# A change to a kernel

A Trainium2 kernel in Tile for eight cores. Each change is traced through the code before it is run; then its result is given, and at the end why.

## The inputs

From the reference program:

~~~python
kernel_name = 'mk_early_fusion_d1_tok_img1024_r4_e52a6f'
~~~

The reference program's inputs, by name, type and shape, before any split over the cores:

~~~text
x: bfloat16 [32, 3, 64, 64]
txt: bfloat16 [32, 128, 256]
L0_tok_W: bfloat16 [256, 768]
L0_tok_b: bfloat16 [256]
L0_tok_pos_emb: bfloat16 [16, 256]
L0_attn_time_decay: bfloat16 [256]
L0_attn_time_first: bfloat16 [256]
L0_attn_time_mix: bfloat16 [256]
L0_attn_Wk: bfloat16 [256, 256]
L0_attn_Wv: bfloat16 [256, 256]
L0_attn_Wr: bfloat16 [256, 256]
L0_attn_Wo: bfloat16 [256, 256]
L0_ffn_w_gate: bfloat16 [768, 256]
L0_ffn_w_up: bfloat16 [768, 256]
L0_ffn_w_down: bfloat16 [256, 768]
~~~

## The kernel

This version passes the check below.

~~~python
from concourse import mybir
from concourse.dve_ops import TENSOR_TENSOR_REDUCE_ADD_MAX, TENSOR_TENSOR_REDUCE_MULT_MAX
from concourse.libnrt import CoreAddress, get_dma_mask_from_physical, logical_to_physical_core_id
F32 = mybir.dt.float32
BF16 = mybir.dt.bfloat16
I16 = mybir.dt.int16
U16 = mybir.dt.uint16
I32 = mybir.dt.int32
ACT = mybir.ActivationFunctionType
ALU = mybir.AluOpType
AX = mybir.AxisListType
ENG = mybir.EngineType
ALL = ("core_a", "core_b", "hbm")
GROUPS = [list(range(8))]
QMAX = 32767.0
NP = [128, 128, 128, 128, 64]
CHIP = 8
ARMS = 256
def input_shard_spec():
    return {
        "x": (ALL, None, None, None),
        "txt": (ALL, None, None),
        "L0_ffn_w_gate": (ALL, None),
        "L0_ffn_w_up": (ALL, None),
        "L0_ffn_w_down": (ALL, None),
    }
def kernel(tc, ins, outs):
    with tc.sbuf_pool(name="sb", bufs=1) as sb, tc.psum_pool(name="ps", bufs=1) as ps:
        with tc.manual_schedule(engines={ENG.PE, ENG.Activation, ENG.DVE, ENG.Pool, ENG.SP}):
            body(tc, ins, outs[0], sb, ps)
def body(tc, ins, out, sb, ps):
    nc = tc.nc
    V, S, G, T = nc.vector, nc.scalar, nc.gpsimd, nc.tensor
    x, txt = ins["x"], ins["txt"]
    def pair_f(n, bank):
        return ps.tile([128, 2, 512], F32, name=n, offset=bank * 2048)
    def bank_f(n, bank):
        return ps.tile([128, 512], F32, name=n, offset=bank * 2048)
    def bank_bf(n, bank):
        return ps.tile([128, 1024], BF16, name=n, offset=bank * 2048)
    wev = sb.tile([128, 8, 576], BF16, name="wev")
    evx = sb.tile([1, 8, 1], F32, name="evx")
    evf = sb.tile([1, 8, 4], F32, name="evf")
    fev = [sb.tile([128 if i < 4 else 64, 8, 256], BF16, name=f"fev{i}") for i in range(5)]
    txt_sb = sb.tile([128, 4, 256], BF16, name="txt_sb")
    x_sb = sb.tile([48, 1024], BF16, name="x_sb")
    wt_sb = sb.tile([128, 2, 768], BF16, name="wt_sb")
    pos_sb = sb.tile([16, 256], BF16, name="pos_sb")
    bias_sb = sb.tile([1, 256], BF16, name="bias_sb")
    par_sb = sb.tile([6, 128], BF16, name="par_sb")
    wa_sb = sb.tile([128, 4, 2, 256], BF16, name="wa_sb")
    wf_sb = sb.tile([128, 768], BF16, name="wf_sb")
    def load(dst, src):
        nc.sync.dma_start(out=dst, in_=src)
    def load_wa(i, n):
        load(wa_sb[:, i], ins[n][:, :].rearrange("(a p) c -> p a c", p=128))
    id_b = sb.tile([128, 128], BF16, name="id_b")
    G.memset(id_b[:], 0.0)
    G.affine_select(
        out=id_b[:], in_=id_b[:], compare_op=ALU.not_equal, fill=1.0, base=0,
        pattern=[[-1, 128]], channel_multiplier=1,
    )
    load(txt_sb[:], txt[:, :, :].rearrange("b p d -> p b d"))
    load(x_sb[:], x[:, :, :, :].rearrange("b c (y r) w -> (b c y) (r w)", r=16))
    load(wt_sb[:], ins["L0_tok_W"][:, :].rearrange("(a p) f -> p a f", p=128))
    for i, n in ((2, "L0_attn_time_mix"), (0, "L0_attn_time_decay"), (1, "L0_attn_time_first")):
        G.dma_start(out=par_sb[2 * i : 2 * i + 2, :], in_=ins[n][:].rearrange("(o p) -> o p", p=128))
    load_wa(0, "L0_attn_Wk")
    load(pos_sb[:], ins["L0_tok_pos_emb"][:, :])
    load(bias_sb[:], ins["L0_tok_b"][:].rearrange("(o d) -> o d", o=1))
    load_wa(1, "L0_attn_Wv")
    load_wa(2, "L0_attn_Wr")
    load(wf_sb[0:96, 0:256], ins["L0_ffn_w_gate"][:, :])
    load(wf_sb[0:96, 256:512], ins["L0_ffn_w_up"][:, :])
    load(wf_sb[96:128, :], ins["L0_ffn_w_down"][:, :])
    load_wa(3, "L0_attn_Wo")
    S.preload_act_table_set("natural_log_exp_and_others")
    def const(shape, dt, val, nm):
        t = sb.tile(shape, dt, name=nm)
        V.memset(t[:], val)
        return t
    ones_f = const([1, 128], F32, 1.0, "ones_f")
    ones_b = const([1, 64], BF16, 1.0, "ones_b")
    wz = const([128, 512], BF16, 0.0, "wz")
    def warm(nm, bank, n, rhs):
        pj = bank_f(f"warm_{nm}", bank)
        for _ in range(n):
            T.matmul(pj[:, 0 : rhs.shape[-1]], wz[:, 0:128], rhs, start=True, stop=True)
    warm("a", 7, 9, wz[:])
    epsk = const([128, 1], F32, 1e-16, "epsk")
    c60 = const([128, 1], F32, 60.0, "c60")
    c40 = const([128, 1], F32, 40.0, "c40")
    eps_sb = const([128, 1], F32, 1e-5, "eps_sb")
    xT = sb.tile([128, 2, 4, 145], BF16, name="xT")
    yk = sb.tile([128, 2, 4, 145], F32, name="yk")
    ykv = sb.tile([128, 2, 4, 145], F32, name="ykv")
    xn = sb.tile([128, 5, 256], F32, name="xn")
    xmx = const([128, 5], F32, 0.0, "xmx")
    for t in (xT, yk, ykv):
        V.memset(t[:, :, :, 0:1], 0.0)
    V.memset(wf_sb[0:96, 512:768], 0.0)
    id_f = sb.tile([128, 128], F32, name="id_f")
    G.tensor_copy(id_f[:], id_b[:])
    sel = sb.tile([16, 4, 16], BF16, name="sel")
    G.tensor_copy(sel[:], id_b[0:16, 0:16].unsqueeze(1).to_broadcast([16, 4, 16]))
    dec = sb.tile([128, 2, 4, 145], F32, name="dec")
    G.memset(dec[:], 1.0)
    G.memset(dec[:, :, :, 0:1], 0.0)
    class LN:
        def __init__(self, nm):
            self.mv = sb.tile([128, 5, 2], F32, name=f"mv_{nm}")
            self.st = sb.tile([128, 5, 6], F32, name=f"st_{nm}")
            self.rs = sb.tile([128, 5], F32, name=f"rs_{nm}")
            self.nb = sb.tile([128, 5], F32, name=f"nb_{nm}")
        def stats(self, i, ap):
            V.bn_stats(self.st[0 : NP[i], i, :], ap)
        def aggr(self, i):
            V.bn_aggr(self.mv[0 : NP[i], i, :], self.st[0 : NP[i], i, :])
        def rstd(self, a, b):
            n = NP[a]
            S.activation(self.rs[0:n, a:b], self.mv[0:n, a:b, 1], ACT.Ln, bias=eps_sb[0:n])
            S.activation(self.rs[0:n, a:b], self.rs[0:n, a:b], ACT.Exp, scale=-0.5)
        def nbias(self, a, b):
            n = NP[a]
            V.scalar_tensor_tensor(self.nb[0:n, a:b], self.mv[0:n, a:b, 0], -1.0, self.rs[0:n, a:b], ALU.mult, ALU.mult)
        def apply(self, eng, i, dst, ap):
            n = NP[i]
            if eng is S:
                S.activation(dst, ap, ACT.Identity, scale=self.rs[0:n, i : i + 1], bias=self.nb[0:n, i : i + 1])
            else:
                eng.tensor_scalar(dst, ap, self.rs[0:n, i : i + 1], self.nb[0:n, i : i + 1], ALU.mult, ALU.add)
    c7 = 1.0 / 7.0
    M = 12582912.0
    wmax = sb.tile([128, 24], F32, name="wmax")
    ws = sb.tile([128, 24], F32, name="ws")
    we = sb.tile([128, 24], F32, name="we")
    wd = sb.tile([128, 24], F32, name="wd")
    wr = sb.tile([128, 24], F32, name="wr")
    wq = sb.tile([128, 768], F32, name="wq")
    wqb = sb.tile([128, 768], BF16, name="wqb")
    def blk(t):
        return t[:].rearrange("p (n k) -> p n k", k=32)
    def bcol(t):
        return t[:].unsqueeze(2).to_broadcast([128, 24, 32])
    def dequant():
        V.tensor_reduce(wmax[:], blk(wf_sb), AX.X, ALU.max, apply_absolute_value=True)
        yield
        V.tensor_scalar_mul(ws[:], wmax[:], c7)
        yield
        for last in range(2):
            V.scalar_tensor_tensor(we[:], ws[:], 8.0, wmax[:], ALU.mult, ALU.subtract)
            yield
            V.tensor_tensor(we[:], ws[:], we[:], ALU.subtract)
            yield
            if not last:
                V.scalar_tensor_tensor(ws[:], we[:], c7, ws[:], ALU.mult, ALU.add)
                yield
        V.scalar_tensor_tensor(wd[:], wmax[:], -0.5714285714 * 2.0**-24, we[:], ALU.mult, ALU.is_gt)
        V.tensor_scalar_max(ws[:], ws[:], 1e-12)
        yield
        V.tensor_scalar(wd[:], wd[:], -(2.0**-15), 1.0, ALU.mult, ALU.add)
        V.reciprocal(wr[:], ws[:])
        yield
        V.tensor_tensor(wr[:], wr[:], wd[:], ALU.mult)
        yield
        V.tensor_tensor(blk(wq), blk(wf_sb), bcol(wr), ALU.mult)
        yield
        V.tensor_scalar(wq[:], wq[:], 192.0, M - 192.0, ALU.add, ALU.add)
        yield
        V.scalar_tensor_tensor(blk(wqb), blk(wq), -M, bcol(ws), ALU.add, ALU.mult)
    deq = dequant()
    ln1 = LN("a")
    xh = sb.tile([128, 5, 256], BF16, name="xh")
    for b in range(4):
        ln1.stats(b, txt_sb[:, b, :])
        if b:
            ln1.aggr(b - 1)
    xr = sb.tile([48, 4, 256], BF16, name="xr")
    V.tensor_copy(
        xr[:].rearrange("p n (y q) -> p n y q", q=16), x_sb[:].rearrange("p (y n q) -> p n y q", n=4, q=16)
    )
    ln1.aggr(3)
    ln1.rstd(0, 4)
    pxp = bank_bf("pxp", 6)
    for h in range(2):
        for nx in range(4):
            q = (h * 4 + nx) * 48
            T.transpose(pxp[:, q : q + 48], xr[:, nx, h * 128 : h * 128 + 128], id_b[0:48, 0:48])
    ptw = [bank_bf(f"ptw{h}", h) for h in range(2)]
    for half in range(2):
        for k in range(3):
            f = half * 3 + k
            for a in range(2):
                T.transpose(ptw[half][:, k * 256 + a * 128 : k * 256 + a * 128 + 128], wt_sb[:, a, f * 128 : f * 128 + 128], id_b[:])
    pp = bank_bf("pp", 5)
    T.transpose(pp[:, 0:6], par_sb[:], id_b[0:6, 0:6])
    def pta_transposes(c):
        pt = bank_bf(f"pta{c}", 2 + c)
        for i in range(3):
            for a in range(2):
                T.transpose(pt[:, i * 256 + a * 128 : i * 256 + a * 128 + 128], wa_sb[:, i, a, c * 128 : c * 128 + 128], id_b[:])
        return pt[:, 0:768].rearrange("p (i o) -> p i o", i=3)
    pT = sb.tile([128, 6, 64], BF16, name="pT")
    for c in range(3):
        for h in range(2):
            V.tensor_copy(
                pT[:, 2 * c + h, :].rearrange("p (b y n) -> p b y n", b=4, y=4),
                pxp[:, h * 192 : h * 192 + 192].rearrange("p (n b c y) -> p c b y n", n=4, b=4, c=3)[:, c],
            )
        if c == 0:
            ln1.nbias(0, 4)
    wtT = sb.tile([128, 6, 256], BF16, name="wtT")
    S.copy(wtT[:, 0:3, :], ptw[0][:, 0:768].rearrange("p (k o) -> p k o", k=3))
    V.tensor_copy(wtT[:, 3:6, :], ptw[1][:, 0:768].rearrange("p (k o) -> p k o", k=3))
    ln1.apply(S, 0, xh[:, 0, :], txt_sb[:, 0, :])
    for b in (1, 2, 3):
        ln1.apply(G, b, xh[:, b, :], txt_sb[:, b, :])
    par = sb.tile([128, 6], F32, name="par")
    V.tensor_copy(par[:], pp[:, 0:6])
    next(deq)
    tm = par[:, 4:6]
    tm1 = sb.tile([128, 2], F32, name="tm1")
    V.tensor_scalar(tm1[:], tm, -1.0, 1.0, ALU.mult, ALU.add)
    next(deq)
    wm = sb.tile([128, 2, 2, 3, 256], BF16, name="wm")
    def img_matmul(dst, stop):
        for f in range(6):
            T.matmul(dst, pT[:, f], wtT[:, f, :], start=(f == 0), stop=False)
        T.matmul(dst, sel[:].rearrange("p b n -> p (b n)"), pos_sb[:], start=False, stop=False)
        T.matmul(dst, ones_b[:], bias_sb[:], start=False, stop=stop)
    pta0 = pta_transposes(0)
    ph_img = bank_f("ph_img", 4)[0:64, 0:256]
    img_matmul(ph_img, True)
    pta1 = pta_transposes(1)
    S.activation(wm[:, 0, 0], pta0, ACT.Copy, scale=tm[:, 0:1])
    V.tensor_scalar_mul(wm[:, 0, 1], pta0, tm1[:, 0:1])
    next(deq)
    dec2 = sb.tile([128, 2], F32, name="dec2")
    fw = sb.tile([128, 2], F32, name="fw")
    S.activation(dec2[:], par[:, 0:2], ACT.Exp)
    S.activation(fw[:], par[:, 2:4], ACT.Exp)
    S.activation(dec2[:], dec2[:], ACT.Exp, scale=-1.0)
    for o in range(2):
        G.tensor_scalar(dec[:, o], dec[:, o], dec2[:, o : o + 1], 1.0, ALU.mult, ALU.mult)
    pxt = [bank_bf(f"pxt{o}", 6 + o) for o in range(2)]
    for b in (0, 1, 2, 3):
        for o in range(2):
            T.transpose(pxt[o][:, b * 144 + 16 : b * 144 + 144], xh[:, b, o * 128 : o * 128 + 128], id_b[:])
    warm("b", 5, 8, wz[:])
    ln1.stats(4, ph_img)
    next(deq)
    ln1.aggr(4)
    next(deq)
    ln1.rstd(4, 5)
    V.tensor_scalar_mul(wm[:, 1, 1], pta1, tm1[:, 1:2])
    next(deq)
    ln1.nbias(4, 5)
    next(deq)
    V.tensor_scalar_mul(wm[:, 1, 0], pta1, tm[:, 1:2])
    next(deq)
    ln1.apply(S, 4, xh[0:64, 4, :], ph_img)
    for o in range(2):
        T.transpose(
            pxt[o][:, 0:576].rearrange("p (b t) -> p b t", b=4)[:, :, 0:16],
            xh[0:64, 4, o * 128 : o * 128 + 128], id_b[0:64, 0:64],
        )
    for o in range(2):
        (V.tensor_copy if o else S.copy)(xT[:, o, :, 1:145], pxt[o][:, 0:576].rearrange("p (b t) -> p b t", b=4))
    for _ in range(4):
        next(deq)
    gsb = sb.tile([128, 6, 576], F32, name="gsb")
    usb = sb.tile([128, 6, 576], F32, name="usb")
    def part(t, k):
        return t[:, 2 * k : 2 * k + 2, :].rearrange("p o (b t) -> p o b t", b=4)
    zk, den, er = part(gsb, 0), part(gsb, 1), part(gsb, 2)
    num, man, ex = part(usb, 0), part(usb, 1), part(usb, 2)
    sk = sb.tile([128, 2, 4, 145], F32, name="sk")
    skv = sb.tile([128, 2, 4, 145], F32, name="skv")
    rw = sb.tile([128, 2, 4, 144], BF16, name="rw")
    rwi = sb.tile([128, 2, 4, 16], BF16, name="rwi")
    def fl(ap):
        return ap.rearrange("p b t -> p (b t)")
    def bt(pt):
        return pt[:, :, 0:288].rearrange("p a (c t) -> p a c t", c=2)
    def b4(ap):
        return ap.rearrange("p (a c) t -> p a c t", a=2)
    def kvr(nm, i, o, bank):
        pt = pair_f(f"{nm}{o}", bank)
        for hf in range(2):
            for c in range(2):
                for s in range(2):
                    T.matmul(
                        pt[:, hf, 0:288], wm[:, c, s, i, o * 128 : o * 128 + 128],
                        xT[:, c, 2 * hf : 2 * hf + 2, 1 - s : 145 - s], start=(c == 0 and s == 0), stop=(c == 1 and s == 1),
                    )
        return pt
    def y_(o):
        return yk[:, o, :, 1:145]
    def yv_(o):
        return ykv[:, o, :, 1:145]
    def scan(dst, src, o):
        V.tensor_tensor_scan(fl(dst[:, o]), fl(dec[:, o]), fl(src[:, o]), 0.0, ALU.mult, ALU.add)
    def exp_min(dst, tmp, pt, o, sgn, cl):
        S.activation(b4(tmp[:, o]), bt(pt), ACT.Relu, scale=-sgn, bias=cl[:])
        S.activation(dst, tmp[:, o], ACT.Exp, scale=-1.0, bias=cl[:])
    def den_scale(o):
        S.activation(den[:, o], y_(o), ACT.Identity, scale=fw[:, o : o + 1], bias=epsk[:])
    def den_add(o):
        G.tensor_tensor(den[:, o], den[:, o], sk[:, o, :, 0:144], ALU.add)
    def split_bits(o):
        di, mi, ei = den[:, o].bitcast(I32), man[:, o].bitcast(I32), ex[:, o].bitcast(I32)
        V.tensor_scalar(mi, di, 0x007FFFFF, 0x3F800000, ALU.bitwise_and, ALU.bitwise_or)
        V.tensor_scalar(ei, di, 0x7F800000, 0x7F800000, ALU.bitwise_and, ALU.bitwise_xor)
    def sig_den(o):
        V.scalar_tensor_tensor(man[:, o], er[:, o], 1.0, man[:, o], ALU.add, ALU.mult)
        S.activation(man[:, o], man[:, o], ACT.Ln)
        S.activation(man[:, o], man[:, o], ACT.Exp, scale=-1.0)
    pk0 = kvr("pk", 0, 0, 0)
    pk1 = kvr("pk", 0, 1, 2)
    pv0 = kvr("pv", 1, 0, 4)
    exp_min(y_(0), zk, pk0, 0, 1.0, c60)
    den_scale(0)
    exp_min(y_(1), zk, pk1, 1, 1.0, c60)
    den_scale(1)
    for _ in deq:
        pass
    scan(sk, yk, 0)
    scan(sk, yk, 1)
    V.tensor_tensor(b4(yv_(0)), b4(y_(0)), bt(pv0), ALU.mult)
    den_add(0)
    den_add(1)
    pr0 = kvr("pr", 2, 0, 6)
    pv1 = kvr("pv", 1, 1, 0)
    pr1 = kvr("pr", 2, 1, 2)
    exp_min(er[:, 0], zk, pr0, 0, -1.0, c40)
    exp_min(er[:, 1], zk, pr1, 1, -1.0, c40)
    woT = sb.tile([128, 2, 256], BF16, name="woT")
    pto = bank_bf("pto", 4)
    for c in range(2):
        for a in range(2):
            T.transpose(pto[:, c * 256 + a * 128 : c * 256 + a * 128 + 128], wa_sb[:, 3, a, c * 128 : c * 128 + 128], id_b[:])
    S.activation(woT[:], pto[:, 0:512].rearrange("p (c o) -> p c o", c=2), ACT.Copy, scale=0.5)
    pw = bank_bf("pw", 5)
    for h in range(2):
        T.transpose(pw[:, h * 96 : h * 96 + 96], wqb[0:96, h * 128 : h * 128 + 128], id_b[0:96, 0:96])
        T.transpose(pw[:, 192 + h * 96 : 288 + h * 96], wqb[0:96, 256 + h * 128 : 384 + h * 128], id_b[0:96, 0:96])
    for c in range(6):
        T.transpose(pw[:, 384 + c * 32 : 416 + c * 32], wqb[96:128, c * 128 : c * 128 + 128], id_b[96:128, 96:128])
    wmine = sb.tile([128, 576], BF16, name="wmine")
    S.copy(wmine[:], pw[:, 0:576])
    split_bits(0)
    sig_den(0)
    S.activation(num[:, 0], yv_(0), ACT.Copy, scale=fw[:, 0:1])
    scan(skv, ykv, 0)
    V.tensor_tensor(b4(yv_(1)), b4(y_(1)), bt(pv1), ALU.mult)
    split_bits(1)
    sig_den(1)
    scan(skv, ykv, 1)
    G.tensor_tensor(man[:, 0], man[:, 0], ex[:, 0], ALU.mult)
    G.tensor_tensor(num[:, 0], num[:, 0], skv[:, 0, :, 0:144], ALU.add)
    G.tensor_tensor(rw[:, 0], num[:, 0], man[:, 0], ALU.mult)
    G.tensor_copy(rwi[:, 0], rw[:, 0, :, 0:16])
    V.tensor_tensor(man[:, 1], man[:, 1], ex[:, 1], ALU.mult)
    V.scalar_tensor_tensor(num[:, 1], yv_(1), fw[:, 1:2], skv[:, 1, :, 0:144], ALU.mult, ALU.add)
    V.tensor_tensor(rw[:, 1], num[:, 1], man[:, 1], ALU.mult)
    V.tensor_copy(rwi[:, 1], rw[:, 1, :, 0:16])
    with tc.collective(
        replica_groups=GROUPS, shared_outs=[wev[:], evx[:], evf[:]] + [f[:, 1:8, :] for f in fev], sems=9
    ) as cc:
        def bcast(k, dst, src, pat):
            inc = cc.remote_dma_broadcast_einops(dst, src, remote_sem=cc.sems[k], repeat=pat)
            cc.wait_inc(cc.sems[k], inc, acquire=[dst])
        bcast(0, wev[:], wmine[:], "R p f -> S p R f")
        wgu = sb.tile([128, 2, 2, 768], BF16, name="wgu")
        for t in range(2):
            for h in range(2):
                G.tensor_copy(
                    wgu[:, t, h, :].rearrange("p (r i) -> p r i", r=8),
                    wev[:, :, t * 192 + h * 96 : t * 192 + h * 96 + 96],
                )
        ln2 = LN("b")
        hm = sb.tile([128, 5, 256], F32, name="hm")
        hp = [bank_f(f"ph{i}", (2, 3, 6, 7, 1)[i])[0 : NP[i], 0:256] for i in range(5)]
        V.memset(ln2.mv[:], 1.0)
        def wo_half(i, o):
            lhs = rw[:, o, i, 16:144] if i < 4 else rwi[:, o].rearrange("p b n -> p (b n)")
            T.matmul(hp[i], lhs, woT[:, o, :], start=False, stop=(o == 1))
        for i in range(4):
            T.matmul(hp[i], id_b[:], txt_sb[:, i, :], start=True, stop=False)
        img_matmul(hp[4], False)
        warm("c", 0, 8, wz[:])
        for i in range(5):
            wo_half(i, 0)
        for i in range(5):
            wo_half(i, 1)
        def ln2_apply(a, b):
            ln2.rstd(a, b)
        def ln2_max(a, b):
            for j in range(a, b):
                V.tensor_reduce(xmx[0 : NP[j], j : j + 1], xn[0 : NP[j], j, :], AX.X, ALU.max, apply_absolute_value=True)
        ln2.stats(0, hp[0])
        ln2.stats(1, hp[1])
        ln2.aggr(0)
        ln2.aggr(1)
        ln2_apply(0, 2)
        ln2.stats(2, hp[2])
        ln2.stats(3, hp[3])
        ln2.nbias(0, 2)
        ln2.stats(4, hp[4])
        for i in (2, 3, 4):
            ln2.aggr(i)
        ln2.apply(S, 0, xn[:, 0, :], hp[0])
        ln2_apply(2, 5)
        ln2.apply(V, 1, xn[:, 1, :], hp[1])
        ln2_max(0, 1)
        ln2.nbias(2, 5)
        ln2.apply(S, 2, xn[:, 2, :], hp[2])
        ln2.apply(S, 4, xn[0:64, 4, :], hp[4])
        ln2.apply(V, 3, xn[:, 3, :], hp[3])
        ln2_max(1, 2)
        ln2_max(3, 4)
        ln2_max(2, 3)
        ln2_max(4, 5)
        xmax = sb.tile([128, 1], F32, name="xmax")
        V.tensor_reduce(xmax[:], xmx[:], AX.X, ALU.max)
        def chip_max(loc, k, nm, slot, ev, banks, between=None):
            pm = bank_f(f"cm_{nm}", banks[0])
            T.transpose(pm[0:k, 0:128], loc, id_f[:])
            mine = sb.tile([k, 1], F32, name=f"mine_{nm}")
            V.tensor_reduce(mine[:], pm[0:k, 0:128], AX.X, ALU.max)
            bcast(slot, ev[:], mine[:], "R p f -> S f R p")
            if between is not None:
                between()
            pq = bank_f(f"cq_{nm}", banks[1])
            T.matmul(pq[:, 0 : 8 * k], ones_f[:], ev[:].rearrange("o r k -> o (r k)"), start=True, stop=True)
            red = sb.tile([128, k], F32, name=f"red_{nm}")
            V.tensor_reduce(red[:], pq[:, 0 : 8 * k].rearrange("p (r k) -> p k r", r=8), AX.X, ALU.max)
            return red
        dum = sb.tile([128, 1], F32, name="dum")
        S.activation(dum[:], xmx[:, 4:5], ACT.Sigmoid)
        for i in range(5):
            S.copy(hm[0 : NP[i], i, :], hp[i])
        gx = chip_max(xmax[:], 1, "x", 1, evx, (5, 5), lambda: warm("x0", 0, 3, wz[:]))
        sx = sb.tile([128, 1], F32, name="sx")
        V.tensor_scalar(sx[:], gx[:], 1.0 / QMAX, 1e-12, ALU.mult, ALU.max)
        ix = sb.tile([128, 1], F32, name="ix")
        V.reciprocal(ix[:], sx[:])
        xi = sb.tile([128, 5, 256], I16, name="xi")
        xb = sb.tile([128, 5, 256], BF16, name="xb")
        pxt2 = [bank_bf(f"pxt2{o}", 4 + o) for o in range(2)]
        x2 = sb.tile([128, 2, 576], BF16, name="x2")
        for i in range(5):
            n = NP[i]
            if i == 0:
                warm("x1", 0, 3, wz[:])
            if i in (2, 4):
                S.activation(xi[0:n, i], xn[0:n, i], ACT.Copy, scale=ix[0:n])
            elif i == 3:
                G.tensor_scalar(xi[0:n, i], xn[0:n, i], ix[0:n], 1.0, ALU.mult, ALU.mult)
            else:
                V.tensor_scalar_mul(xi[0:n, i], xn[0:n, i], ix[0:n])
            V.tensor_copy(xb[0:n, i], xi[0:n, i])
            for o in range(2):
                T.transpose(pxt2[o][:, i * 128 : i * 128 + n], xb[0:n, i, o * 128 : o * 128 + 128], id_b[0:n, 0:n])
            if i in (0, 4):
                warm(f"x2{i}", 0, 1 if i == 0 else 3, wz[:, 0:256])
        S.copy(x2[:, 0, :], pxt2[0][:, 0:576])
        V.tensor_copy(x2[:, 1, :], pxt2[1][:, 0:576])
        def gu_matmul(pt, t, c):
            for hf in range(2):
                for h in range(2):
                    T.matmul(
                        pt[:, hf, 0:288], wgu[:, t, h, c * 128 : c * 128 + 128],
                        x2[:, h, hf * 288 : hf * 288 + 288], start=(h == 0), stop=(h == 1),
                    )
        ga = sb.tile([128, 6, 576], F32, name="ga")
        ua = sb.tile([128, 6, 576], F32, name="ua")
        sga = sb.tile([128, 3, 576], F32, name="sga")
        dm = [
            t[:].rearrange("p o b t -> p (o b t)")[:, j * 576 : j * 576 + 576] for t in (sk, skv) for j in range(2)
        ]
        mx = sb.tile([128, 4, 6], F32, name="mx")
        def a2(ap):
            return ap.rearrange("p (a t) -> p a t", a=2)
        def mulmax(out_, a, b, m):
            V.tensor_tensor_reduce(out=out_, in0=a, in1=b, scale=1.0, scalar=0.0, op0=ALU.mult, op1=ALU.max, accum_out=m)
        def absmax(q, c):
            V.tensor_reduce(mx[:, q, c : c + 1], (ga, ua)[q][:, c], AX.X, ALU.max)
        def pair_sub(q, c, j):
            t = (ga, ua)[q]
            G.tensor_tensor(dm[j], t[:, c - 1], t[:, c], ALU.subtract)
        def pair_relu(eng, j):
            if eng is S:
                S.activation(dm[j], dm[j], ACT.Relu)
            else:
                eng.tensor_scalar(dm[j], dm[j], 0.0, 1.0, ALU.max, ALU.mult)
        def pair_max(q, c, j):
            V.tensor_tensor_reduce(
                out=dm[j], in0=dm[j], in1=(ga, ua)[q][:, c], scale=1.0, scalar=0.0, op0=ALU.add, op1=ALU.max,
                accum_out=mx[:, q, c : c + 1],
            )
        V.memset(mx[:], 0.0)
        pus = {}
        def copy_u(c):
            S.activation(a2(usb[:, c]), pus[c][:, :, 0:288], ACT.Copy, scale=sx[:])
        for c in range(6):
            pg, pu = pair_f(f"pg{c}", 4 * (c % 2)), pair_f(f"pu{c}", 4 * (c % 2) + 2)
            s_ = sga[:, c % 3]
            if c >= 3:
                pus[c] = pu
            gu_matmul(pg, 0, c)
            gu_matmul(pu, 1, c)
            S.activation(a2(ga[:, c]), pg[:, :, 0:288], ACT.Abs, scale=sx[:])
            if c in (3, 5):
                pair_relu(S, c - 3)
            S.activation(a2(s_), pg[:, :, 0:288], ACT.Sigmoid, scale=sx[:])
            S.activation(a2(ua[:, c]), pu[:, :, 0:288], ACT.Abs, scale=sx[:])
            if c == 2:
                pair_sub(0, 2, 0)
                pair_sub(1, 2, 1)
                pair_relu(G, 1)
            if c == 4:
                copy_u(3)
                pair_sub(0, 4, 2)
                pair_sub(1, 4, 3)
            if c == 5:
                pair_relu(S, 3)
            if c in (0, 5):
                absmax(0, c)
            if c in (3, 5):
                pair_max(0, c - 1, c - 3)
            mulmax(s_, s_, ga[:, c], mx[:, 2, c : c + 1])
            if c == 4:
                pair_max(1, 2, 1)
            if c in (0, 5):
                absmax(1, c)
            mulmax(s_, s_, ua[:, c], mx[:, 3, c : c + 1])
        pair_max(1, 4, 3)
        mxl = sb.tile([128, 4], F32, name="mxl")
        V.tensor_reduce(mxl[:], mx[:], AX.X, ALU.max)
        def again(c):
            pus[c] = pair_f(f"pu{c}b", (2, 6)[c % 2])
            gu_matmul(pus[c], 1, c)
            copy_u(c)
        copy_u(4)
        copy_u(5)
        warm("u", 4, 5, wz[:])
        again(0)
        order = (4, 0, 1, 2, 3)
        def gate_tile(k):
            i = order[k]
            n = NP[i]
            pt = pair_f(f"pq{i}", (4, 2, 6)[k % 3])
            for c in range(6):
                for h in range(2):
                    T.matmul(
                        pt[:, c // 4, (c % 4) * 128 : (c % 4) * 128 + n], wgu[:, 0, h, c * 128 : c * 128 + 128],
                        x2[:, h, i * 128 : i * 128 + n], start=(h == 0), stop=(h == 1),
                    )
            return pt[:].rearrange("p a f -> p (a f)").rearrange("p (c t) -> p c t", t=128)[:, 0:6, 0:n]
        pgs = {}
        def first_tiles():
            again(1)
            again(2)
            pgs[0] = gate_tile(0)
        gm = chip_max(mxl[:], 4, "f", 2, evf, (0, 1), first_tiles)
        pgs[1] = gate_tile(1)
        pgs[2] = gate_tile(2)
        sc = sb.tile([128, 4], F32, name="sc")
        isc = sb.tile([128, 4], F32, name="isc")
        mm4 = sb.tile([128, 4], F32, name="mm4")
        V.tensor_scalar(sc[:], gm[:], 1.0 / QMAX, 1e-12, ALU.mult, ALU.max)
        V.reciprocal(isc[:], sc[:])
        V.tensor_scalar_mul(mm4[:, 0:1], isc[:, 0:1], sx[:])
        V.scalar_tensor_tensor(mm4[:, 2:3], sc[:, 0:1], 1.0 / 65536.0, isc[:, 2:3], ALU.mult, ALU.mult)
        V.scalar_tensor_tensor(mm4[:, 3:4], sc[:, 2:3], sc[:, 1:2], isc[:, 3:4], ALU.mult, ALU.mult)
        gq = sb.tile([128, 6, 576], I16, name="gq")
        uq = sb.tile([128, 6, 576], I16, name="uq")
        sq = sb.tile([128, 6, 576], U16, name="sq")
        ob = sb.tile([128, 6, 576], BF16, name="ob")
        sg = gsb
        fin = [fev[i][:, 0, :] for i in range(5)]
        ov = out[:, :, :].rearrange("(r b) t d -> b t r d", b=4)
        def sl(i):
            return slice(i * 128, i * 128 + NP[i])
        def quant_g(k):
            s = sl(order[k])
            if k == 1:
                V.tensor_scalar_mul(gq[:, :, s], pgs[k], mm4[:, 0:1])
            else:
                S.activation(gq[:, :, s], pgs[k], ACT.Copy, scale=mm4[:, 0:1])
            S.activation(sg[:, :, s], gq[:, :, s], ACT.Sigmoid, scale=sc[:, 0:1])
        def quant_u(k):
            s = sl(order[k])
            G.tensor_scalar(uq[:, :, s], usb[:, :, s], isc[:, 1:2], 1.0, ALU.mult, ALU.mult)
        def quant_s(i):
            s = sl(i)
            if i == order[0]:
                V.tensor_scalar(sq[:, :, s], sg[:, :, s], 65536.0, 1.0, ALU.mult, ALU.mult)
            else:
                G.tensor_scalar(sq[:, :, s], sg[:, :, s], 65536.0, 1.0, ALU.mult, ALU.mult)
        def mul_s(i):
            s = sl(i)
            V.scalar_tensor_tensor(gq[:, :, s], gq[:, :, s], mm4[:, 2:3], sq[:, :, s], ALU.mult, ALU.mult)
        def mul_u(i):
            s = sl(i)
            V.scalar_tensor_tensor(gq[:, :, s], gq[:, :, s], mm4[:, 3:4], uq[:, :, s], ALU.mult, ALU.mult)
        def to_b(i):
            s = sl(i)
            (S.copy if i in order[1:4] else V.tensor_copy)(ob[:, :, s], gq[:, :, s])
        pds = {}
        fo = sb.tile([128, 256], F32, name="fo")
        def down(i):
            n, s = NP[i], sl(i)
            pds[i] = bank_f(f"pd{i}", i % 2)
            for c in range(6):
                T.matmul(pds[i][0:n, 0:256], ob[:, c, s], wev[:, :, 384 + c * 32 : 416 + c * 32], start=(c == 0), stop=(c == 5))
        def finish(i):
            n = NP[i]
            if i in order[0:3]:
                S.activation(fo[0:n], pds[i][0:n, 0:256], ACT.Copy, scale=sc[0:n, 3:4])
                G.tensor_tensor(fin[i], fo[0:n], hm[0:n, i, :], ALU.add)
            else:
                V.scalar_tensor_tensor(fin[i], pds[i][0:n, 0:256], sc[0:n, 3:4], hm[0:n, i, :], ALU.mult, ALU.add)
        def send(i):
            n = NP[i]
            for arm in tc.SwitchCoreId([ENG.Pool, ENG.SP], n=ARMS):
                me, rank = int(arm) % 128, arm.logical % CHIP
                first = arm.logical - rank
                phys = [logical_to_physical_core_id(first + q, arm.node_id_4) for q in range(CHIP)]
                to = CoreAddress.from_physical(phys[0])
                if rank:
                    mask = get_dma_mask_from_physical(me, phys[0])
                    cc.remote_dma(
                        fev[i][:, rank, :], fin[i], remote_sem=cc.sems[3 + i], local_sem=cc.sems[8],
                        pid=to.pnc, routing_id=to.rid, dma_engine_mask=mask,
                    )
                    if i == order[-1]:
                        cc.wait_inc(cc.sems[8], 5 * mask.bit_count(), acquire_for_writing=fin, block_collective=True)
                else:
                    due = sum(get_dma_mask_from_physical(p, phys[0]).bit_count() for p in phys[1:])
                    cc.wait_inc(cc.sems[3 + i], due, acquire=[fev[i][:, 1:8, :]])
                    if i < 4:
                        load(ov[i, 16:144], fev[i][:])
                    else:
                        for b in range(4):
                            load(ov[b, 0:16], fev[i][16 * b : 16 * b + 16])
        quant_u(0)
        quant_g(0)
        quant_g(1)
        for k in range(5 + 3):
            if 2 <= k < 5:
                quant_g(k)
            if k < 5:
                if k + 1 < 5:
                    quant_u(k + 1)
                quant_s(order[k])
            if 1 <= k <= 2:
                pgs[k + 2] = gate_tile(k + 2)
            if 1 <= k <= 5:
                mul_s(order[k - 1])
            if 2 <= k <= 6:
                to_b(order[k - 2])
                down(order[k - 2])
            if 1 <= k <= 5:
                mul_u(order[k - 1])
            if 3 <= k:
                finish(order[k - 3])
                send(order[k - 3])
~~~

## The check

Each version is built for the chip and then run in the instruction-level simulator with its race detector on. The run must end, and the outputs must be finite and agree with the reference within bounds. A version can fail by a data race, a semaphore race, a deadlock, NaN or inf, wrong values, a read of memory that it has not written, or a refusal by the build. The simulator fills memory that was never written with NaN and refuses most reads of bytes that still belong to an earlier tile. Tile gives a tile its slot at its first write; tiles of one tag take their slots in the order in which the code first writes them, while other ready work may be reordered; a deadlock over slots is found when the kernel is built. The race detector takes semaphore waits and drains, with what follows from them, as order. Queue order serves between TensorE's matmuls and transposes, except in the row-tile case below; on another engine it does not order a compute instruction's write after an earlier compute instruction's read, whatever the distance. It also counts as data races, when nothing orders them, two engines on one PSUM bank and 32-partition quadrant, reads included; two matmuls from different row tiles of one tiling mode into one bank and quadrant; and two Pool instructions in which different Q7 cores both read or both write the same 16 partitions, the cores being counted from each operand's start partition. A wait on an engine's compute instruction covers its earlier compute instructions. Most reads of SBUF or PSUM bytes last written under another tensor's name are refused, padding included.

## Change 1, to the kernel above

~~~diff
--- before.py
+++ after.py
@@ -365,7 +365,7 @@
     V.tensor_tensor(rw[:, 1], num[:, 1], man[:, 1], ALU.mult)
     V.tensor_copy(rwi[:, 1], rw[:, 1, :, 0:16])
     with tc.collective(
-        replica_groups=GROUPS, shared_outs=[wev[:], evx[:], evf[:]] + [f[:, 1:8, :] for f in fev], sems=9
+        replica_groups=GROUPS, shared_outs=[wev[:], evx[:], evf[:]] + [f[:, 1:8, :] for f in fev], sems=10
     ) as cc:
         def bcast(k, dst, src, pat):
             inc = cc.remote_dma_broadcast_einops(dst, src, remote_sem=cc.sems[k], repeat=pat)
@@ -602,28 +602,37 @@
         def mul_s(i):
             s = sl(i)
             V.scalar_tensor_tensor(gq[:, :, s], gq[:, :, s], mm4[:, 2:3], sq[:, :, s], ALU.mult, ALU.mult)
-        def mul_u(i):
-            s = sl(i)
+        parts = [(i, 0, NP[i]) for i in order[:4]] + [(order[4], 0, 64), (order[4], 64, 128)]
+        def ps_(k):
+            i, a, b = parts[k]
+            return slice(i * 128 + a, i * 128 + b)
+        def mul_u(k):
+            s = ps_(k)
             V.scalar_tensor_tensor(gq[:, :, s], gq[:, :, s], mm4[:, 3:4], uq[:, :, s], ALU.mult, ALU.mult)
-        def to_b(i):
-            s = sl(i)
-            (S.copy if i in order[1:4] else V.tensor_copy)(ob[:, :, s], gq[:, :, s])
+        def to_b(k):
+            s = ps_(k)
+            (S.copy if 1 <= k <= 3 else V.tensor_copy)(ob[:, :, s], gq[:, :, s])
         pds = {}
         fo = sb.tile([128, 256], F32, name="fo")
-        def down(i):
-            n, s = NP[i], sl(i)
-            pds[i] = bank_f(f"pd{i}", i % 2)
+        def down(k):
+            i, a, b = parts[k]
+            pds[k] = bank_f(f"pd{k}", k % 2)
             for c in range(6):
-                T.matmul(pds[i][0:n, 0:256], ob[:, c, s], wev[:, :, 384 + c * 32 : 416 + c * 32], start=(c == 0), stop=(c == 5))
-        def finish(i):
-            n = NP[i]
-            if i in order[0:3]:
-                S.activation(fo[0:n], pds[i][0:n, 0:256], ACT.Copy, scale=sc[0:n, 3:4])
-                G.tensor_tensor(fin[i], fo[0:n], hm[0:n, i, :], ALU.add)
+                T.matmul(
+                    pds[k][0:b, 0:256], ob[:, c, i * 128 : i * 128 + b], wev[:, :, 384 + c * 32 : 416 + c * 32],
+                    start=(c == 0), stop=(c == 5),
+                )
+        def finish(k):
+            i, a, b = parts[k]
+            if k < 3:
+                S.activation(fo[a:b], pds[k][a:b, 0:256], ACT.Copy, scale=sc[a:b, 3:4])
+                G.tensor_tensor(fin[i], fo[a:b], hm[a:b, i, :], ALU.add)
             else:
-                V.scalar_tensor_tensor(fin[i], pds[i][0:n, 0:256], sc[0:n, 3:4], hm[0:n, i, :], ALU.mult, ALU.add)
-        def send(i):
-            n = NP[i]
+                V.scalar_tensor_tensor(
+                    fin[i][a:b], pds[k][a:b, 0:256], sc[a:b, 3:4], hm[a:b, i, :], ALU.mult, ALU.add
+                )
+        def send(k):
+            i, a, b = parts[k]
             for arm in tc.SwitchCoreId([ENG.Pool, ENG.SP], n=ARMS):
                 me, rank = int(arm) % 128, arm.logical % CHIP
                 first = arm.logical - rank
@@ -632,23 +641,23 @@
                 if rank:
                     mask = get_dma_mask_from_physical(me, phys[0])
                     cc.remote_dma(
-                        fev[i][:, rank, :], fin[i], remote_sem=cc.sems[3 + i], local_sem=cc.sems[8],
+                        fev[i][a:b, rank, :], fin[i][a:b], remote_sem=cc.sems[3 + k], local_sem=cc.sems[9],
                         pid=to.pnc, routing_id=to.rid, dma_engine_mask=mask,
                     )
-                    if i == order[-1]:
-                        cc.wait_inc(cc.sems[8], 5 * mask.bit_count(), acquire_for_writing=fin, block_collective=True)
+                    if k == 5:
+                        cc.wait_inc(cc.sems[9], 6 * mask.bit_count(), acquire_for_writing=fin, block_collective=True)
                 else:
                     due = sum(get_dma_mask_from_physical(p, phys[0]).bit_count() for p in phys[1:])
-                    cc.wait_inc(cc.sems[3 + i], due, acquire=[fev[i][:, 1:8, :]])
+                    cc.wait_inc(cc.sems[3 + k], due, acquire=[fev[i][a:b, 1:8, :]])
                     if i < 4:
-                        load(ov[i, 16:144], fev[i][:])
+                        load(ov[i, 16 + a : 16 + b], fev[i][a:b])
                     else:
-                        for b in range(4):
-                            load(ov[b, 0:16], fev[i][16 * b : 16 * b + 16])
+                        for q in range(4):
+                            load(ov[q, 0:16], fev[i][16 * q : 16 * q + 16])
         quant_u(0)
         quant_g(0)
         quant_g(1)
-        for k in range(5 + 3):
+        for k in range(5 + 4):
             if 2 <= k < 5:
                 quant_g(k)
             if k < 5:
@@ -659,11 +668,13 @@
                 pgs[k + 2] = gate_tile(k + 2)
             if 1 <= k <= 5:
                 mul_s(order[k - 1])
-            if 2 <= k <= 6:
-                to_b(order[k - 2])
-                down(order[k - 2])
-            if 1 <= k <= 5:
-                mul_u(order[k - 1])
+            if 2 <= k <= 7:
+                to_b(k - 2)
+                down(k - 2)
+                if 3 <= k <= 5:
+                    warm(f"d{k}", 4, 4, wz[:])
+            if 1 <= k <= 6:
+                mul_u(k - 1)
             if 3 <= k:
-                finish(order[k - 3])
-                send(order[k - 3])
+                finish(k - 3)
+                send(k - 3)
~~~

### Trace

1. The hunks in order.
- `sems=9` becomes `sems=10`.
- `parts` is added. With `order = (4, 0, 1, 2, 3)` and NP = 128,128,128,128,64 it is (4,0,64), (0,0,128), (1,0,128), (2,0,128), (3,0,64), (3,64,128). `ps_(k)` gives its column slice.
- `mul_u` and `to_b` take a part number and touch `gq`, `uq`, `ob`.
- `down` uses tile `pd{k}` in bank k % 2. Its stationary operand is columns i*128 to i*128+b.
- `finish` uses partitions a:b of `fo`, `pds`, `sc`, `hm`, `fin`.
- `send` uses rows a:b, `sems[3 + k]`, local `sems[9]` and count 6. The inner loop variable becomes `q`.
- The loop runs 9 trips. Warm matmuls into bank 4 are added on trips 3, 4 and 5.

2. Loop by hand.
- Trip 1: `mul_s(4)`, then `mul_u(0)` on columns 512:576.
- Trip 2: `mul_s(0)`, `to_b(0)`, `down(0)`, `mul_u(1)`.
- Trip 3: `to_b(1)`, `down(1)`, warm d3, `mul_u(2)`, `finish(0)`, `send(0)`.
- Trip 5: `mul_s(order[4]=3)` on columns 384:512, `to_b(3)`, `down(3)`, warm d5, `mul_u(4)` on 384:448, `finish(2)`.
- Trip 6: `to_b(4)`, `down(4)`, `mul_u(5)` on 448:512, `finish(3)`.
- Trip 7: `to_b(5)`, `down(5)`, `finish(4)`.
- Trip 8: `finish(5)`, `send(5)`.
Each part gets `mul_s`, `mul_u`, `to_b`, `down`, `finish`, `send` once and in that order, and `range(5 + 4)` reaches the last.

3. Does `down(5)` read columns of `ob` that nobody wrote? It has b = 128, so it reads `ob[:, c, 384:512]`. Columns 384:448 come from `to_b(4)` on trip 6 and 448:512 from `to_b(5)` on trip 7. Both precede it under the name `ob`, and Tile makes the waits. Recomputing rows 0:64 into `pd5` costs work only; `finish(5)` reads `pds[5][64:128, 0:256]`, rows whose stationary columns are 448:512. These are the right tokens.

4. Banks 0 and 1. Parts 0..5 use banks 0,1,0,1,0,1.
- `down(2)` on trip 4 follows `finish(0)` on trip 3, so the earlier tile's readers have already been issued. Likewise `down(5)` on trip 7 follows `finish(3)` on trip 6.
- `cm_f` in bank 0 and `cq_f` in bank 1 have their last reads by `V.tensor_reduce` inside `chip_max`, before `sc` exists.
- `down(4)` and `finish(3)` are in different banks.
- On trip 7, `down(5)` writes bank 1 while `finish(4)` reads bank 0.
No two engines meet in a bank without a tile dependency.

5. Accumulation. Each `down` is one group of six matmuls, start on c = 0. The Trainium skill's PSUM page says a first matmul clears bits over the bank and the quadrants it writes. `down(4)` writes rows 0:64, so quadrants 0 and 1; `down(5)` writes all four in the other bank. No group is open beside another in either bank, so the sums are whole. K is 128 rows throughout, so no separate row tiles arise.

6. Can warm d3..d5 overwrite a live gate tile? `gate_tile(k)` takes pairs (4, 2, 6)[k % 3]: k = 0 in banks 4-5, k = 1 in 2-3, k = 2 in 6-7, k = 3 in 4-5, k = 4 in 2-3. Bank 4 therefore holds `pq2` from trip 1. Its only reader is the first activation of `quant_g(3)`, issued at the head of trip 3, ahead of warm d3. The second activation there reads `gq`, not PSUM. The warm tile is placed over the same bytes, so its first write waits for that ACT read. `quant_g(4)` on trip 4 reads banks 2-3. No tile uses banks 4 or 5 after that except the next warm ones, which are TensorE after TensorE.

7. Could that wait close a cycle? PE at warm d3 waits for ACT's `quant_g(3)`. That needs `gate_tile(3)`, issued on PE on trip 1, and `mm4`, from the chip maximum. ACT's work ahead of it on trips 0 to 2 is gate quantisation, whose tiles are earlier on PE. `to_b(1)` on ACT comes after `quant_g(3)`. Nothing ahead needs a later PE instruction, so there is no cycle. `wz` was memset near the start; 512 fp32 columns are exactly one bank.

8. DVE operands of `finish(5)`: output `fin[3][64:128]`, input `pds[5][64:128]`, scalar `sc[64:128, 3:4]`, input `hm[64:128, 3, :]`. All start at partition 64, with one tensor input in PSUM and one in SBUF. The vector page forbids two PSUM tensors and warns of SBUF inputs in different quadrants; neither occurs. `sc` is filled on 128 partitions from `gm`; `hm` row block 3 is copied in full by `S.copy`. For k < 3, a = 0 and b = NP[i], so the whole-slice `fin[i]` matches `fo[a:b]` in shape: 64 rows for tile 4, 128 for tiles 0 and 1.

9. In-place `gq`. `mul_u(4)` and `mul_u(5)` cover disjoint halves after one `mul_s(3)` on all 128 columns. `uq` of tile 3 was written by `quant_u(4)` on trip 3. `to_b(4)` reads 384:448 before `mul_u(5)` writes 448:512. Each element gets the same roundings as before, so values do not change.

10. Semaphores. Indices 0, 1, 2 serve the broadcasts, 3 + k with k = 0..5 gives 3 to 8, and the local one is 9; `sems=10` supplies 0..9. No index has two roles. Each remote semaphore receives one DMA per peer, total `due`, and the receiver waits for that full sum. The local one receives six DMAs of `mask.bit_count()`, and the single wait, at k == 5, is for `6 * mask.bit_count()`; every send has been issued by then. A partial-count wait on a shared semaphore, which the DMA page warns of, does not occur.

11. Would a 64-row send give a different count? Tile 4 is already 64 rows and its `due` uses the same mask counts in the passing code; parts 4 and 5 have the same [64, 256] shape, at start rows 0 and 64. The mask, rather than the row count, supplies both totals.

12. Shared memory on rank 0. Part 4 acquires `fev[3][0:64, 1:8, :]` and loads `ov[3, 16:80]` from `fev[3][0:64]`. Part 5 acquires rows 64:128 and loads `ov[3, 80:144]`. Slot 0 of rows 0:64 was written by `finish(4)`, that of 64:128 by `finish(5)`. Remote writes of part 5 may land during part 4's load, but on other partitions. On senders, `finish(5)` writes rows 64:128 while part 4's DMA reads 0:64: disjoint. The two acquires together cover the declared shared region; how the builder handles a partial acquire is not in the printed lines.

13. Names and shadowing. `b` is now the row bound, and the old loop over `b` became `q`, so the bound is not clobbered. `warm_d3`, `warm_d4`, `warm_d5` and `pd0`..`pd5` are unused elsewhere. `part` and `ps` remain distinct from `parts` and `ps_`. SBUF does not grow.

14. Weighing. No fault follows from the printed lines. The riskiest new access is warm d3 writing bank 4 over `pq2`; it closes with `quant_g(k)` being issued at the head of trip 3 as that tile's only reader. Remaining doubt lies in the partial acquire. The forecast is a pass.

Verdict before the run: it passes the check (chance of passing: 86 in 100).

### Result

The version passed the check.

## Why change 1 passed

A near version read memory that it had not written, or went out of bounds:

~~~text
concourse.bass_interp.WorkerFailure: Worker process crashed during simulation: 1 (exit code 1)
Worker 1 raised RuntimeError: Attempt to read data for sbuf tensor fev4_109 (id: 13) accessed memory that's partially uninitialized
~~~

From that version to this one:

~~~diff
--- before.py
+++ after.py
@@ -653,6 +653,6 @@
                         load(ov[i, 16 + a : 16 + b], fev[i][a:b])
                     else:
-                        for b in range(4):
-                            load(ov[b, 0:16], fev[i][16 * b : 16 * b + 16])
+                        for q in range(4):
+                            load(ov[q, 0:16], fev[i][16 * q : 16 * q + 16])
         quant_u(0)
         quant_g(0)
~~~

The change most easily breaks on a name. In `send`, `i, a, b = parts[k]` is evaluated once per call, before `for arm in tc.SwitchCoreId(...)` builds every arm with the same Python variables. `for q in range(4):` in the rank 0 arm leaves `b` alone, so for part 0 every arm keeps `b` = 64, and each peer pushes `fin[i][a:b]` as 64 rows into `fev[i][a:b, rank, :]`.

In the near version that loop ran over `b`. It leaves `b` = 3, so arms built after a rank 0 arm use rows 0:3. Rows 3:64 of those arms' slots of `fev4` then lack their data, while `load` still reads all 64 rows and eight slots. This agrees with the message, "fev4_109 ... partially uninitialized". The count gives no help, because `mask.bit_count()` does not depend on rows. Only i = 4 enters the loop, which is why `fev4` alone is named. The rule is Python's scoping, read from the code.

The other risks close too. `parts` covers every row once, sems 3 to 8 serve the six parts and 9 the local count of six sends, and `down(5)` reads columns that `to_b(4)` and `to_b(5)` wrote. Warm d3 follows `quant_g(3)`, the last PSUM reader of bank 4.

The trace in hindsight. The forecast was right. Step 13 decided it: "the old loop over `b` became `q`, so the bound is not clobbered" is the line that the near version's failure confirms. It did not spell out that one `b` is shared by all arms, so the damage would appear in later arms and only for tile 4.

Recounted: six parts, trips to 8, banks k % 2, gate tile 3 in banks 4-5, semaphores 0 to 9. Step 8 names one wrong source: the limit of one PSUM tensor input stands on the PSUM page, not on the vector page; its conclusion holds. 

The doubt in steps 12 and 14, how a partial acquire is handled, rested on unprinted builder behaviour; the pass settles that the check accepts the two half acquires. It settles nothing about a chip run.

To carry over. When a change adds a row bound used inside per-core arms built by one Python loop, check that no inner loop in any arm rebinds that name, since later arms would be built with the altered value while their semaphore counts stay the same.
